# A change to a kernel

A Trainium2 kernel in raw Bass. Each change is traced through the code before it is run; then its result is given, and at the end why.

## The inputs

From the reference program:

~~~python
kernel_name = 'mk_conv_seq_d1_conv_nchw256_r2_398f8d'
_drawn_inputs = setup_inputs
def setup_inputs(seed: int=0):
    np.random.seed(seed)
    _w = jnp.asarray
    def _rec_inputs():
        import jax
        import jax.numpy as jnp
        _gk = jax.random.key(seed)
        x = -0.0002928 + 1 * jax.random.normal(jax.random.fold_in(_gk, 1), (4, 128, 32, 32), jnp.float32)
        return x
    x = _rec_inputs()
    def _L0_conv_setup():
        import jax, jax.numpy as jnp
        import numpy as np
        EPS = 1e-05
        N_GROUPS = 4
        key = jax.random.key(seed)
        ks = jax.random.split(key, 4)
        B, C, H, W = (4, 128, 32, 32)
        x = jax.random.normal(ks[0], (B, C, H, W), dtype=jnp.float32)
        gn_gamma = jnp.ones((C,), dtype=jnp.float32)
        gn_beta = jnp.zeros((C,), dtype=jnp.float32)
        w_qkv = jax.random.normal(ks[1], (3 * C, C), dtype=jnp.float32) / np.sqrt(C)
        b_qkv = jnp.zeros((3 * C,), dtype=jnp.float32)
        w_out = jax.random.normal(ks[2], (C, C), dtype=jnp.float32) / np.sqrt(C)
        b_out = jnp.zeros((C,), dtype=jnp.float32)
        return {'x': x, 'gn_gamma': gn_gamma, 'gn_beta': gn_beta, 'w_qkv': w_qkv, 'b_qkv': b_qkv, 'w_out': w_out, 'b_out': b_out}
    _L0_conv_all = _L0_conv_setup()
    _L0_conv_in = {k: v for k, v in _L0_conv_all.items() if k in ('gn_gamma', 'gn_beta', 'w_qkv', 'b_qkv', 'w_out', 'b_out')}
    del _L0_conv_all
    return {'x': x, 'L0_conv_gn_gamma': _L0_conv_in['gn_gamma'], 'L0_conv_gn_beta': _L0_conv_in['gn_beta'], 'L0_conv_w_qkv': _L0_conv_in['w_qkv'], 'L0_conv_b_qkv': _L0_conv_in['b_qkv'], 'L0_conv_w_out': _L0_conv_in['w_out'], 'L0_conv_b_out': _L0_conv_in['b_out']}
def setup_inputs(seed=0):
    import zlib
    import numpy as np
    out = dict(_drawn_inputs(seed))
    spreads = {'L0_conv_gn_gamma': (1.0, 0.2),
     'L0_conv_gn_beta': (0.0, 0.1),
     'L0_conv_b_qkv': (0.0, 0.1),
     'L0_conv_b_out': (0.0, 0.1)}
    factors = {}
    for name, (base, spread) in spreads.items():
        noise = np.random.default_rng([zlib.crc32(name.encode()), seed]).standard_normal(out[name].shape)
        drawn = base * np.exp(spread * noise) if base else spread * noise
        out[name] = jnp.asarray(drawn.astype(out[name].dtype))
    for name, factor in factors.items():
        out[name] = (out[name] * factor).astype(out[name].dtype)
    return out
~~~

## The kernel

This version passes the check below. Lines that stand in the diff are not repeated here, as marked.

~~~python
import concourse.bass as bass
from concourse import mybir
from contextlib import ExitStack
def attention_kernel(nc, x, gamma, beta, w_qkv, b_qkv, w_out, b_out, out):
    fp32 = mybir.dt.float32
    fp32r = mybir.dt.float32r
    ALU = mybir.AluOpType
    ACT = mybir.ActivationFunctionType
    AX = mybir.AxisListType
    BATCHES, C, H, W = x.shape
    N = H * W
    GROUPS = 4
    CG = C // GROUPS
    EPS = 1e-5
    SCALE = float(C) ** -0.5
    HALF = 512
    HALVES = N // HALF
    BLOCKS = N // 128
    QB = HALF // 128
    KB = HALF // 128
    PAIR = BLOCKS // QB
    PJ = 6
    K0, K1, Q0, Q1, VA, VB = range(PJ)
    RING = 4
    x_v = x.rearrange("b c h w -> b c (h w)")
    out_v = out.rearrange("b c h w -> b c (h w)")
    ctx = ExitStack()
    with ctx:
        def sb(name, shape, dt=fp32):
            return ctx.enter_context(nc.sbuf_tensor(name, shape, dt))
        def ps(name, shape):
            return ctx.enter_context(nc.psum_tensor(name, shape, fp32))
        def sem(name):
            return ctx.enter_context(nc.semaphore(name))
        xs = sb("xs", [C, BATCHES * N])
        wqkv = sb("wqkv", [128, 3, C])
        wout = sb("wout", [128, C])
        vec_rows = sb("vec_rows", [6, C])
        vecs = sb("vecs", [C, 6])
        GAMMA, BETA, BQ, BK, BV, BOUT = (vecs[:, i:i + 1] for i in range(6))
        ident = sb("ident", [128, 128])
        group_mean = sb("group_mean", [128, 128])
        minus_half = sb("minus_half", [128, BATCHES])
        wq_hi, wq_lo = sb("wq_hi", [C, C], fp32r), sb("wq_lo", [C, C], fp32r)
        wk_hi, wk_lo = sb("wk_hi", [C, C], fp32r), sb("wk_lo", [C, C], fp32r)
        wout_t = sb("wout_t", [C, C])
        wv_out = sb("wv_out", [C, C])
        bq_scaled = sb("bq_scaled", [C, 1])
        out_bias = sb("out_bias", [C, 1])
        stats = sb("stats", [C, BATCHES * HALVES, 6])
        mean_var = sb("mean_var", [C, BATCHES, 2])
        dev = sb("dev", [C, BATCHES])
        spread = sb("spread", [C, BATCHES])
        var_eps = sb("var_eps", [C, BATCHES])
        rstd = sb("rstd", [C, BATCHES])
        norm_a = sb("norm_a", [C, BATCHES])
        shift = sb("shift", [C, BATCHES])
        norm_b = sb("norm_b", [C, BATCHES])
        y = sb("y", [C, N])
        y_hi, y_lo = sb("y_hi", [C, N], fp32r), sb("y_lo", [C, N], fp32r)
        y_keys = sb("y_keys", [C, N])
        q_hi, q_lo = sb("q_hi", [C, N], fp32r), sb("q_lo", [C, N], fp32r)
        k_hi, k_lo = sb("k_hi", [C, 2 * N], fp32r), sb("k_lo", [C, 2 * N], fp32r)
        v_hi, v_lo = sb("v_hi", [128, N], fp32r), sb("v_lo", [128, N], fp32r)
        neg_max = sb("neg_max", [128, BLOCKS])
        row_sum = sb("row_sum", [128, BLOCKS])
        inv_sum = sb("inv_sum", [128, BLOCKS])
        probs = sb("probs", [128, RING, N])
        pt_hi = sb("pt_hi", [128, 2, BLOCKS, HALF], fp32r)
        pt_lo = sb("pt_lo", [128, 2, BLOCKS, HALF], fp32r)
        result = sb("result", [C, 2, HALF])
        scores = ps("scores", [128, 2, N])
# ... lines 73 to 92 stand in the diff
        s_pj = sem("projected_ready")
        s_pj_hi = sem("projection_head_ready")
        s_pj_lo = sem("projection_tail_ready")
        s_scores = sem("scores_ready")
        s_max = sem("max_ready")
        s_exp = sem("exp_ready")
        s_inv = sem("inv_sum_ready")
        s_probs = sem("probs_normalised")
        s_turned = sem("probs_turned")
        s_pt_hi = sem("turned_head_ready")
        s_pt_lo = sem("turned_tail_ready")
        s_mixed = sem("mixed_chunk_done")
        s_result = sem("result_ready")
        s_stored = [sem("stored_even"), sem("stored_odd")]
        s_pool = sem("pool_go")
        block_ctx = ctx.enter_context(nc.Block())
        def wait(eng, s, value):
            if isinstance(value, int) and value <= 0:
                return
# ... lines 112 to 120 stand in the diff
                sp.dma_start(xs[:, b * N:(b + 1) * N], x_v[b]).then_inc(s_x[b], 16)
            def store(b, g):
                sp.wait_ge(s_result, PAIR_GROUPS * b + g + 1)
                sp.dma_start(out_v[b, :, g * HALF:(g + 1) * HALF] if isinstance(b, int) else
                             out_v[bass.ds(b, 1), :, g * HALF:(g + 1) * HALF].rearrange("b c n -> (b c) n"),
                             result[:, g, :]).then_inc(s_stored[g], 16)
            with sp.Fori(0, BATCHES) as b:
                for g in range(PAIR_GROUPS):
                    store(b, g)
            for g in range(PAIR_GROUPS):
                sp.wait_ge(s_stored[g], 16 * BATCHES)
        @block_ctx.gpsimd
        def _(pool):
            pool.memset(ident[:, :], 0.0).then_inc(s_const, 1)
            pool.memset(group_mean[:, :], 0.0).then_inc(s_const, 1)
            pool.memset(minus_half[:, :], -0.5).then_inc(s_const, 1)
            pool.wait_ge(s_const, 3)
            pool.affine_select(out=ident[:, :], in_=ident[:, :], compare_op=ALU.not_equal, fill=1.0,
                               base=0, pattern=[[-1, 128]], channel_multiplier=1).then_inc(s_const, 1)
            for g in range(GROUPS):
# ... lines 141 to 153 stand in the diff
                pool.wait_ge(s_inv, BLOCKS * b + i + 1)
# ... lines 155 to 180 stand in the diff
                act.dma_start(vec_rows[row:row + rows, :],
# ... lines 182 to 208 stand in the diff
                act.activation(probs[:, i % RING, :], scores[:, i % 2, :], ACT.Exp,
                               bias=neg_max[:, i:i + 1], accum_out=row_sum[:, i:i + 1]).then_inc(s_exp, 1)
            def turned_heads(b, i):
                g = i // QB
                if i % QB == 0:
                    wait(act, s_mixed, QB * (PAIR_GROUPS * b + g - 1))
                for j in range(2):
                    act.wait_ge(s_turned, 2 * (BLOCKS * b + i) + j + 1)
                    act.activation(pt_hi[:, g, j * KB:(j + 1) * KB, i % QB * 128:(i % QB + 1) * 128],
                                   turned[:, j, :].rearrange("p (k n) -> p k n", k=KB),
                                   ACT.Copy).then_inc(s_pt_hi, 1)
            act.wait_ge(s_wt, 1)
# ... lines 221 to 256 stand in the diff
                steps(b + 1, 0, QB)
            steps(BATCHES - 1, QB, BLOCKS, last=True)
# ... lines 259 to 315 stand in the diff
                dve.tensor_reduce(neg_max[:, i:i + 1], scores[:, i % 2, :], AX.X, ALU.max,
                                  negate=True).then_inc(s_max, 1)
            def inverse_sum(b, i):
                dve.wait_ge(s_exp, BLOCKS * b + i + 1)
                dve.reciprocal(inv_sum[:, i:i + 1], row_sum[:, i:i + 1]).then_inc(s_inv, 1)
            def turned_tails(b, i):
                g = i // QB
                for j in range(2):
                    dve.wait_ge(s_pt_hi, 2 * (BLOCKS * b + i) + j + 1)
                    at = (slice(None), g, slice(j * KB, (j + 1) * KB), slice(i % QB * 128, (i % QB + 1) * 128))
                    dve.tensor_tensor(pt_lo[at], turned[:, j, :].rearrange("p (k n) -> p k n", k=KB),
                                      pt_hi[at].bitcast(fp32), ALU.subtract).then_inc(s_pt_lo, 1)
            def results(b, g):
                group = PAIR_GROUPS * b + g
                dve.wait_ge(s_mixed, QB * (group + 1))
                if not isinstance(b, int) or b >= 1:
                    dve.wait_ge(s_stored[g], 16 * b)
# ... lines 333 to 391 stand in the diff
            steps(BATCHES - 1, QB, BLOCKS, last=True)
# ... lines 393 to 418 stand in the diff
                    for j in range(KB):
                        key = ((p - VA) * KB + j) * 128
                        mm = pe.matmul(projected[:, j * 128:(j + 1) * 128], y_keys[:, key:key + 128],
                                       wv_out[:, :], start=True, stop=True)
                mm.then_inc(s_pj, 1)
            def block_scores(b, i):
                if i == 0:
                    pe.wait_ge(s_pj_lo, PJ * b + Q0 + 1)
                if i == QB:
                    pe.wait_ge(s_pj_lo, PJ * b + Q1 + 1)
                wait(pe, s_exp, BLOCKS * b + i - 1)
                query = slice(i * 128, (i + 1) * 128)
                keys = [bass.ds(b % 2 * N + h * HALF, HALF) for h in range(HALVES)]
                to = [scores[:, i % 2, h * HALF:(h + 1) * HALF] for h in range(HALVES)]
                for h in range(HALVES):
                    pe.matmul(to[h], q_hi[:, query], k_hi[:, keys[h]], start=True, stop=False)
                    pe.matmul(to[h], q_hi[:, query], k_lo[:, keys[h]], start=False, stop=False)
                for h in range(HALVES):
                    mm = pe.matmul(to[h], q_lo[:, query], k_hi[:, keys[h]], start=False, stop=True)
                mm.then_inc(s_scores, 1)
            def turn(b, i):
                pe.wait_ge(s_probs, BLOCKS * b + i + 1)
                for j in range(2):
                    wait(pe, s_pt_lo, 2 * (BLOCKS * b + i - 1) + j + 1)
                    for k in range(KB):
                        key = (j * KB + k) * 128
                        mm = pe.transpose(turned[:, j, k * 128:(k + 1) * 128],
                                          probs[:, i % RING, key:key + 128], ident[:, :])
                    mm.then_inc(s_turned, 1)
            def mix(b, g, chunk):
                group = PAIR_GROUPS * b + g
                if chunk == 0:
                    wait(pe, s_result, group)
                if chunk % 2 == 0:
                    pe.wait_ge(s_pt_lo, 2 * (QB * group + QB - 1) + chunk // 2 + 1)
                    if g == 0:
                        pe.wait_ge(s_pj_lo, PJ * b + (VA, VB)[chunk // 2] + 1)
                for k in range(PAIR * chunk, PAIR * (chunk + 1)):
                    channels = slice(k * 128, (k + 1) * 128)
                    pe.matmul(mixed[:, :], v_hi[:, channels], pt_hi[:, g, k, :], start=(k == 0), stop=False)
                    pe.matmul(mixed[:, :], v_hi[:, channels], pt_lo[:, g, k, :], start=False, stop=False)
                    mm = pe.matmul(mixed[:, :], v_lo[:, channels], pt_hi[:, g, k, :], start=False,
                                   stop=(k == BLOCKS - 1))
# ... lines 462 to 514 stand in the diff
            steps(BATCHES - 1, QB, BLOCKS, last=True)
# ... lines 516 to 525 stand in the diff
    import numpy as _np
    import concourse.bacc as _bacc
    from concourse import mybir as _mybir
    from concourse.bass_utils import run_bass_kernel_spmd as _run
    nc = _bacc.Bacc("TRN2", target_bir_lowering=False, num_devices=1)
    arrays, args = {}, []
    for name in _INS:
        a = _np.ascontiguousarray(inputs[name])
        arrays[f"in_{name}_dram"] = a
        args.append(nc.dram_tensor(f"in_{name}_dram", a.shape, _mybir.dt.from_np(a.dtype), kind="ExternalInput").ap())
    shape = inputs['x'].shape
    args.append(nc.dram_tensor("out_0_dram", shape, _mybir.dt.float32, kind="ExternalOutput").ap())
    attention_kernel(nc, *args)
    r = _run(nc, [arrays], core_ids=[0])
    return r.results[0]["out_0_dram"]
~~~

## The check

Each version is built for the chip and then run in the instruction-level simulator with its race detector on. The run must end, and the outputs must be finite and agree with the reference within bounds. A version can fail by a data race, a semaphore race, a deadlock, NaN or inf, wrong values, a read of memory that it has not written, or a refusal by the build. The simulator fills memory that was never written with NaN and refuses most reads of bytes that still belong to an earlier tile.

## Change 1, to the kernel above

~~~diff
--- before.py
+++ after.py
@@ -73,20 +73,29 @@
         turned = ps("turned", [128, 2, HALF])
         mixed = ps("mixed", [C, HALF])
         projected = ps("projected", [128, HALF])
+        FIRST_BANK = (projected, mixed, turned[:, 0, :], turned[:, 1, :])
         s_x = [sem(f"x_loaded{b}") for b in range(BATCHES)]
+        s_x_half = sem("second_half_of_first_x_loaded")
         s_w = sem("weights_loaded")
         s_vecs = sem("vectors_loaded")
         s_vecs_turned = sem("vectors_turned")
         s_vecs_ready = sem("vectors_ready")
         s_const = sem("constants_made")
-        s_stat = sem("stats_step")
-        s_gmean = sem("group_sums_ready")
+        s_step = sem("dve_step")
+        s_means = sem("channel_means_ready")
+        s_gmean = sem("group_means_ready")
+        s_spread = sem("channel_spreads_ready")
+        s_gvar = sem("group_variances_ready")
+        s_var_eps = sem("variance_eps_ready")
         s_rstd = sem("rstd_ready")
         s_norm = sem("norm_ready")
         s_wt = sem("weights_turned")
         s_wt_hi = sem("weight_heads_ready")
         s_wt_done = sem("weights_evacuated")
         s_y = sem("y_ready")
+        s_y_first = sem("half_of_first_y_ready")
+        s_y_hi_first = sem("half_of_first_y_head_ready")
+        s_y_lo_first = sem("half_of_first_y_tail_ready")
         s_y_hi = sem("y_head_ready")
         s_y_lo = sem("y_tail_ready")
         s_y_keys = sem("y_keys_ready")
@@ -112,9 +121,7 @@
             eng.wait_ge(s, value)
         @block_ctx.sync
         def _(sp):
-            for h in range(HALVES):
-                sp.dma_start(xs[:, h * HALF:(h + 1) * HALF],
-                             x_v[0, :, h * HALF:(h + 1) * HALF]).then_inc(s_x[0], 16)
+            sp.dma_start(xs[:, 0:HALF], x_v[0, :, 0:HALF]).then_inc(s_x[0], 16)
             sp.dma_start(wqkv[:, :, :], w_qkv.rearrange("(t p) c -> p t c", p=128)).then_inc(s_w, 16)
             sp.dma_start(wout[:, :], w_out).then_inc(s_w, 16)
             for b in range(1, BATCHES):
@@ -141,13 +148,11 @@
                 pool.wait_ge(s_const, 4 + g)
                 pool.memset(group_mean[g * CG:(g + 1) * CG, g * CG:(g + 1) * CG], 1.0 / CG).then_inc(s_const, 1)
             def rstd_of(lo, hi, n):
-                pool.wait_ge(s_stat, n)
+                pool.wait_ge(s_var_eps, n)
                 pool.tensor_tensor(rstd[:, lo:hi], var_eps[:, lo:hi], minus_half[:, lo:hi],
                                    ALU.pow).then_inc(s_rstd, 1)
             def y_tail(c):
-                pool.wait_ge(s_y_hi, c + 1)
-                if not isinstance(c, int) or c >= 1:
-                    pool.wait_ge(s_pj, PJ * c - PJ + Q1 + 1)
+                pool.wait_ge(s_y_hi, c)
                 pool.tensor_tensor(y_lo[:, :], y[:, :], y_hi[:, :].bitcast(fp32),
                                    ALU.subtract).then_inc(s_y_lo, 1)
             def normalise(b, i):
@@ -155,26 +160,27 @@
                 pool.sem_inc(s_pool, 1)
                 pool.tensor_scalar(probs[:, i % RING, :], probs[:, i % RING, :], inv_sum[:, i:i + 1], 1.0,
                                    ALU.mult, ALU.mult).then_inc(s_probs, 1)
-            rstd_of(0, 1, STAT_VAR_FIRST)
-            y_tail(0)
-            rstd_of(1, BATCHES, STAT_VAR_REST)
+            rstd_of(0, 1, 1)
             normalise(0, 0)
             normalise(0, 1)
-            def steps(b, lo, hi, last=False):
+            def steps(b, lo, hi, last=False, first=False):
                 for i in range(lo, hi):
+                    if i == 3:
+                        y_tail(b + 1)
                     if i + 2 < BLOCKS:
                         normalise(b, i + 2)
                     elif not last:
                         normalise(b + 1, i + 2 - BLOCKS)
-                    if i == 1:
-                        y_tail(b + 1)
-            steps(0, 0, QB)
+                    if first and i == 0:
+                        rstd_of(1, BATCHES, 2)
+            steps(0, 0, QB, first=True)
             with pool.Fori(0, BATCHES - 1) as b:
                 steps(b, QB, BLOCKS)
                 steps(b + 1, 0, QB)
             steps(BATCHES - 1, QB, BLOCKS, last=True)
         @block_ctx.scalar
         def _(act):
+            act.dma_start(xs[:, HALF:N], x_v[0, :, HALF:N]).then_inc(s_x_half, 16)
             row = 0
             for v in (gamma, beta, b_qkv, b_out):
                 rows = v.shape[0] // C
@@ -182,27 +188,27 @@
                               v.rearrange("(t c) -> t c", c=C)).then_inc(s_vecs, 16)
                 row += rows
             def y_head(c):
-                act.wait_ge(s_y, c + 1)
-                if not isinstance(c, int) or c >= 1:
-                    act.wait_ge(s_pj, PJ * c - PJ + Q1 + 1)
+                act.wait_ge(s_y, c)
+                act.wait_ge(s_pj, PJ * c - PJ + Q1 + 1)
                 act.activation(y_hi[:, :], y[:, :], ACT.Copy).then_inc(s_y_hi, 1)
             def keep_y(c):
-                act.wait_ge(s_y, c + 1)
+                wait(act, s_y, c)
                 if not isinstance(c, int) or c >= 1:
                     act.wait_ge(s_pj, PJ * c)
                 act.activation(y_keys[:, :], y[:, :], ACT.Copy).then_inc(s_y_keys, 1)
-            def projection_head(c, p):
+            def projection_head(c, p, bank=projected):
                 act.wait_ge(s_pj, PJ * c + p + 1)
+                bank = bank[:, 0:HALF]
                 if p in (K0, K1):
                     half = bass.ds(c % 2 * N + (p - K0) * HALF, HALF)
-                    act.activation(k_hi[:, half], projected[:, :], ACT.Identity, bias=BK).then_inc(s_pj_hi, 1)
+                    act.activation(k_hi[:, half], bank, ACT.Identity, bias=BK).then_inc(s_pj_hi, 1)
                 elif p in (Q0, Q1):
                     half = bass.ds((p - Q0) * HALF, HALF)
-                    act.activation(q_hi[:, half], projected[:, :], ACT.Identity,
+                    act.activation(q_hi[:, half], bank, ACT.Identity,
                                    bias=bq_scaled[:, :]).then_inc(s_pj_hi, 1)
                 else:
                     half = bass.ds((p - VA) * HALF, HALF)
-                    act.activation(v_hi[:, half], projected[:, :], ACT.Copy).then_inc(s_pj_hi, 1)
+                    act.activation(v_hi[:, half], bank, ACT.Copy).then_inc(s_pj_hi, 1)
             def exponentials(b, i):
                 act.wait_ge(s_max, BLOCKS * b + i + 1)
                 wait(act, s_turned, 2 * (BLOCKS * b + i - RING + 1))
@@ -221,36 +227,35 @@
             act.activation(wq_hi[:, :], turned[:, 0, 0:C], ACT.Copy, scale=SCALE).then_inc(s_wt_hi, 1)
             act.wait_ge(s_wt, 2)
             act.activation(wk_hi[:, :], turned[:, 1, 0:C], ACT.Copy).then_inc(s_wt_hi, 1)
-            y_head(0)
+            for h in range(HALVES):
+                half = slice(h * HALF, (h + 1) * HALF)
+                act.wait_ge(s_y_first, h + 1)
+                act.activation(y_hi[:, half], y[:, half], ACT.Copy).then_inc(s_y_hi_first, 1)
             act.wait_ge(s_wt_done, 3)
+            for p in (K0, K1, Q0, Q1):
+                projection_head(0, p, FIRST_BANK[p])
+            exponentials(0, 0)
             keep_y(0)
-            for p in (K0, K1, Q0):
-                projection_head(0, p)
-            exponentials(0, 0)
-            projection_head(0, Q1)
             exponentials(0, 1)
-            def steps(b, lo, hi, last=False):
+            def steps(b, lo, hi, last=False, first=False):
                 for i in range(lo, hi):
+                    if i == 4:
+                        projection_head(b, VB)
+                    if i == 5 and not last:
+                        projection_head(b + 1, K1)
                     turned_heads(b, i)
+                    if i == 2:
+                        projection_head(b, VA)
+                    if i in (4, 5, 7) and not last:
+                        projection_head(b + 1, {4: K0, 5: Q0, 7: Q1}[i])
                     if i + 2 < BLOCKS:
                         exponentials(b, i + 2)
                     elif not last:
                         exponentials(b + 1, i + 2 - BLOCKS)
-                    if i == 0:
+                    if i == 2:
                         y_head(b + 1)
-                    if i == 2:
-                        projection_head(b, VA)
-                    if i == 3:
-                        projection_head(b, VB)
-                    if not last:
-                        if i == 4:
-                            projection_head(b + 1, K0)
-                            projection_head(b + 1, K1)
-                        if i == 5:
-                            projection_head(b + 1, Q0)
-                            keep_y(b + 1)
-                        if i == 7:
-                            projection_head(b + 1, Q1)
+                    if i == 6 and not last:
+                        keep_y(b + 1)
             steps(0, 0, QB)
             with act.Fori(0, BATCHES - 1) as b:
                 steps(b, QB, BLOCKS)
@@ -259,57 +264,69 @@
         @block_ctx.vector
         def _(dve):
             steps_done = [0]
-            def link(ins):
+            def step(ins):
                 steps_done[0] += 1
-                ins.then_inc(s_stat, 1)
-                dve.wait_ge(s_stat, steps_done[0])
-            def channel_stats(b):
-                dve.wait_ge(s_x[b], 32 if b == 0 else 16)
-                for h in range(HALVES):
-                    link(dve.bn_stats(stats[:, b * HALVES + h, :],
-                                      xs[:, b * N + h * HALF:b * N + (h + 1) * HALF]))
-                link(dve.bn_aggr(mean_var[:, b, :], stats[:, b * HALVES:(b + 1) * HALVES, :]
-                                 .rearrange("p a k -> p (a k)")))
-            def group_norm(lo, hi, n):
-                gm, gv = projected[:, lo:hi], projected[:, 8 + lo:8 + hi]
+                ins.then_inc(s_step, 1)
+            def own_steps():
+                dve.wait_ge(s_step, steps_done[0])
+            def half_stats(b, h):
+                if b > 0:
+                    dve.wait_ge(s_x[b], 16)
+                else:
+                    dve.wait_ge((s_x[0], s_x_half)[h], 16)
+                step(dve.bn_stats(stats[:, b * HALVES + h, :],
+                                  xs[:, b * N + h * HALF:b * N + (h + 1) * HALF]))
+            def channel_stats(lo, hi):
+                own_steps()
+                for b in range(lo, hi):
+                    mm = dve.bn_aggr(mean_var[:, b, :], stats[:, b * HALVES:(b + 1) * HALVES, :]
+                                     .rearrange("p a k -> p (a k)"))
+                    mm.then_inc(s_means, 1)
+            def channel_spreads(lo, hi, n, sums):
                 dve.wait_ge(s_gmean, n)
-                link(dve.tensor_tensor(dev[:, lo:hi], mean_var[:, lo:hi, 0], gm, ALU.subtract))
-                link(dve.tensor_tensor(spread[:, lo:hi], dev[:, lo:hi], dev[:, lo:hi], ALU.mult))
-                link(dve.tensor_tensor(spread[:, lo:hi], spread[:, lo:hi], mean_var[:, lo:hi, 1], ALU.add))
-                dve.wait_ge(s_gmean, n + 1)
-                link(dve.tensor_scalar(var_eps[:, lo:hi], gv, EPS, None, ALU.add))
-                assert steps_done[0] == (STAT_VAR_FIRST if lo == 0 else STAT_VAR_REST)
-                dve.wait_ge(s_rstd, (n + 1) // 2)
-                if lo == 0:
-                    dve.wait_ge(s_vecs_turned, 1)
-                    dve.tensor_copy(vecs[:, :], mixed[:, C:C + 6]).then_inc(s_vecs_ready, 1)
-                    dve.wait_ge(s_vecs_ready, 1)
-                link(dve.tensor_scalar(norm_a[:, lo:hi], rstd[:, lo:hi], GAMMA, None, ALU.mult))
-                link(dve.tensor_tensor(shift[:, lo:hi], norm_a[:, lo:hi], gm, ALU.mult))
+                step(dve.tensor_tensor(dev[:, lo:hi], mean_var[:, lo:hi, 0], sums[:, lo:hi], ALU.subtract))
+                own_steps()
+                step(dve.tensor_tensor(spread[:, lo:hi], dev[:, lo:hi], dev[:, lo:hi], ALU.mult))
+                own_steps()
+                dve.tensor_tensor(spread[:, lo:hi], spread[:, lo:hi], mean_var[:, lo:hi, 1],
+                                  ALU.add).then_inc(s_spread, 1)
+            def variances(lo, hi, n, sums):
+                dve.wait_ge(s_gvar, n)
+                dve.tensor_scalar(var_eps[:, lo:hi], sums[:, 8 + lo:8 + hi], EPS, None,
+                                  ALU.add).then_inc(s_var_eps, 1)
+            def coefficients(lo, hi, n, sums):
+                dve.wait_ge(s_rstd, n)
+                step(dve.tensor_scalar(norm_a[:, lo:hi], rstd[:, lo:hi], GAMMA, None, ALU.mult))
+                own_steps()
+                step(dve.tensor_tensor(shift[:, lo:hi], norm_a[:, lo:hi], sums[:, lo:hi], ALU.mult))
+                own_steps()
                 dve.tensor_scalar(norm_b[:, lo:hi], shift[:, lo:hi], -1.0, BETA,
                                   ALU.mult, ALU.add).then_inc(s_norm, 1)
-                dve.wait_ge(s_norm, (n + 1) // 2)
+                dve.wait_ge(s_norm, n)
             def normalised(c, source):
-                if not isinstance(c, int) or c >= 1:
-                    dve.wait_ge(s_y_lo, c)
-                    dve.wait_ge(s_y_keys, c)
+                if isinstance(c, int) and c == 1:
+                    dve.wait_ge(s_y_lo_first, HALVES)
+                else:
+                    dve.wait_ge(s_y_lo, c - 1)
+                dve.wait_ge(s_y_keys, c)
                 dve.tensor_scalar(y[:, :], xs[:, bass.ds(source * N, N)], norm_a[:, bass.ds(source, 1)],
                                   norm_b[:, bass.ds(source, 1)], ALU.mult, ALU.add).then_inc(s_y, 1)
-            def projection_tail(c, p):
+            def projection_tail(c, p, bank=projected):
                 dve.wait_ge(s_pj_hi, PJ * c + p + 1)
+                bank = bank[:, 0:HALF]
                 if p in (K0, K1):
                     half = bass.ds(c % 2 * N + (p - K0) * HALF, HALF)
-                    dve.scalar_tensor_tensor(out=k_lo[:, half], in0=projected[:, :], scalar=BK,
+                    dve.scalar_tensor_tensor(out=k_lo[:, half], in0=bank, scalar=BK,
                                              in1=k_hi[:, half].bitcast(fp32), op0=ALU.add,
                                              op1=ALU.subtract).then_inc(s_pj_lo, 1)
                 elif p in (Q0, Q1):
                     half = bass.ds((p - Q0) * HALF, HALF)
-                    dve.scalar_tensor_tensor(out=q_lo[:, half], in0=projected[:, :], scalar=bq_scaled[:, :],
+                    dve.scalar_tensor_tensor(out=q_lo[:, half], in0=bank, scalar=bq_scaled[:, :],
                                              in1=q_hi[:, half].bitcast(fp32), op0=ALU.add,
                                              op1=ALU.subtract).then_inc(s_pj_lo, 1)
                 else:
                     half = bass.ds((p - VA) * HALF, HALF)
-                    dve.tensor_tensor(v_lo[:, half], projected[:, :], v_hi[:, half].bitcast(fp32),
+                    dve.tensor_tensor(v_lo[:, half], bank, v_hi[:, half].bitcast(fp32),
                                       ALU.subtract).then_inc(s_pj_lo, 1)
             def maximum(b, i):
                 dve.wait_ge(s_scores, BLOCKS * b + i + 1)
@@ -333,59 +350,80 @@
                 dve.scalar_tensor_tensor(out=result[:, g, :], in0=mixed[:, :], scalar=out_bias[:, :],
                                          in1=xs[:, bass.ds(b * N + g * HALF, HALF)], op0=ALU.add,
                                          op1=ALU.add).then_inc(s_result, 1)
-            channel_stats(0)
-            group_norm(0, 1, 1)
-            normalised(0, 0)
+            half_stats(0, 0)
+            half_stats(0, 1)
+            channel_stats(0, 1)
+            dve.wait_ge(s_vecs_turned, 1)
+            dve.tensor_copy(vecs[:, :], scores[:, 0, 0:6]).then_inc(s_vecs_ready, 1)
+            channel_spreads(0, 1, 1, projected)
             dve.wait_ge(s_wt_hi, 1)
             dve.scalar_tensor_tensor(out=wq_lo[:, :], in0=turned[:, 0, 0:C], scalar=SCALE,
                                      in1=wq_hi[:, :].bitcast(fp32), op0=ALU.mult,
                                      op1=ALU.subtract).then_inc(s_wt_done, 1)
+            variances(0, 1, 1, projected)
             dve.wait_ge(s_wt_hi, 2)
             dve.tensor_tensor(wk_lo[:, :], turned[:, 1, 0:C], wk_hi[:, :].bitcast(fp32),
                               ALU.subtract).then_inc(s_wt_done, 1)
+            dve.wait_ge(s_vecs_ready, 1)
             dve.tensor_scalar(bq_scaled[:, :], BQ, SCALE, None, ALU.mult).then_inc(s_wt_done, 1)
             dve.wait_ge(s_wt, 3)
             dve.tensor_copy(wout_t[:, :], mixed[:, 0:C]).then_inc(s_wt_done, 1)
-            for p in (K0, K1, Q0):
-                projection_tail(0, p)
+            coefficients(0, 1, 1, projected)
+            for h in range(HALVES):
+                half = slice(h * HALF, (h + 1) * HALF)
+                dve.tensor_scalar(y[:, half], xs[:, half], norm_a[:, 0:1], norm_b[:, 0:1],
+                                  ALU.mult, ALU.add).then_inc(s_y_first, 1)
+            for h in range(HALVES):
+                half = slice(h * HALF, (h + 1) * HALF)
+                dve.wait_ge(s_y_hi_first, h + 1)
+                dve.tensor_tensor(y_lo[:, half], y[:, half], y_hi[:, half].bitcast(fp32),
+                                  ALU.subtract).then_inc(s_y_lo_first, 1)
+            half_stats(1, 0)
+            projection_tail(0, K0, FIRST_BANK[K0])
+            projection_tail(0, K1, FIRST_BANK[K1])
+            projection_tail(0, Q0, FIRST_BANK[Q0])
+            projection_tail(0, Q1, FIRST_BANK[Q1])
+            half_stats(1, 1)
+            half_stats(2, 0)
+            maximum(0, 0)
             dve.wait_ge(s_wt, 4)
             dve.tensor_copy(wv_out[:, :], scores[:, 1, 0:C]).then_inc(s_wt_done, 1)
             dve.tensor_tensor(out_bias[:, :], scores[:, 1, C:C + 1], BOUT, ALU.add).then_inc(s_wt_done, 1)
-            maximum(0, 0)
-            projection_tail(0, Q1)
             inverse_sum(0, 0)
+            half_stats(2, 1)
             maximum(0, 1)
-            for b in range(1, BATCHES):
-                channel_stats(b)
+            half_stats(3, 0)
             inverse_sum(0, 1)
-            group_norm(1, BATCHES, 3)
-            def steps(b, lo, hi, last=False):
+            half_stats(3, 1)
+            channel_stats(1, BATCHES)
+            def steps(b, lo, hi, last=False, first=False):
                 for i in range(lo, hi):
                     ahead = (b, i + 2) if i + 2 < BLOCKS else (b + 1, i + 2 - BLOCKS)
+                    if i == 4:
+                        projection_tail(b, VB)
+                    if i == 5 and not last:
+                        projection_tail(b + 1, K1)
                     if i + 2 < BLOCKS or not last:
                         maximum(*ahead)
                     turned_tails(b, i)
+                    if i == 2:
+                        projection_tail(b, VA)
+                    if i in (4, 5, 7) and not last:
+                        projection_tail(b + 1, {4: K0, 5: Q0, 7: Q1}[i])
                     if i + 2 < BLOCKS or not last:
                         inverse_sum(*ahead)
-                    if i == 0:
+                    if first and i == 0:
+                        channel_spreads(1, BATCHES, 2, mixed)
+                        variances(1, BATCHES, 2, mixed)
+                    if first and i == 1:
+                        coefficients(1, BATCHES, 2, mixed)
+                    if i == 2:
                         normalised(b + 1, (b + 1) % BATCHES)
-                    if i == 2:
-                        projection_tail(b, VA)
-                    if i == 3:
-                        projection_tail(b, VB)
-                        if not isinstance(b, int) or b >= 1:
-                            results(b - 1, 1)
-                    if not last:
-                        if i == 4:
-                            projection_tail(b + 1, K0)
-                            projection_tail(b + 1, K1)
-                        if i == 5:
-                            projection_tail(b + 1, Q0)
-                        if i == 7:
-                            projection_tail(b + 1, Q1)
+                    if i == 3 and not first:
+                        results(b - 1, 1)
                     if i == 7:
                         results(b, 0)
-            steps(0, 0, QB)
+            steps(0, 0, QB, first=True)
             with dve.Fori(0, BATCHES - 1) as b:
                 steps(b, QB, BLOCKS)
                 steps(b + 1, 0, QB)
@@ -393,26 +431,28 @@
             results(BATCHES - 1, 1)
         @block_ctx.tensor
         def _(pe):
-            def group_sums(lo, hi, stat_mean, stat_var):
-                pe.wait_ge(s_stat, stat_mean)
-                pe.matmul(projected[:, lo:hi], group_mean[:, :], mean_var[:, lo:hi, 0],
+            def group_means(lo, hi, sums):
+                pe.wait_ge(s_means, hi)
+                pe.matmul(sums[:, lo:hi], group_mean[:, :], mean_var[:, lo:hi, 0],
                           start=True, stop=True).then_inc(s_gmean, 1)
-                pe.wait_ge(s_stat, stat_var)
-                pe.matmul(projected[:, 8 + lo:8 + hi], group_mean[:, :], spread[:, lo:hi],
-                          start=True, stop=True).then_inc(s_gmean, 1)
+            def group_variances(lo, hi, n, sums):
+                pe.wait_ge(s_spread, n)
+                pe.matmul(sums[:, 8 + lo:8 + hi], group_mean[:, :], spread[:, lo:hi],
+                          start=True, stop=True).then_inc(s_gvar, 1)
             def split_product(to, w_hi, w_lo, m_hi, m_lo):
                 pe.matmul(to, w_hi, m_hi, start=True, stop=False)
                 pe.matmul(to, w_hi, m_lo, start=False, stop=False)
                 return pe.matmul(to, w_lo, m_hi, start=False, stop=True)
-            def projection(c, p):
-                wait(pe, s_pj_lo, PJ * c + p)
-                if p == K0:
-                    pe.wait_ge(s_y_lo, c + 1)
+            def projection(c, p, bank=projected):
+                if bank is projected:
+                    wait(pe, s_pj_lo, PJ * c + p)
+                if p == K0 and not isinstance(c, int):
+                    pe.wait_ge(s_y_lo, c)
                 if p in (K0, K1, Q0, Q1):
                     h = (p - K0) % 2
                     w_hi, w_lo = (wk_hi, wk_lo) if p in (K0, K1) else (wq_hi, wq_lo)
                     half = slice(h * HALF, (h + 1) * HALF)
-                    mm = split_product(projected[:, :], w_hi[:, :], w_lo[:, :], y_hi[:, half], y_lo[:, half])
+                    mm = split_product(bank[:, 0:HALF], w_hi[:, :], w_lo[:, :], y_hi[:, half], y_lo[:, half])
                 else:
                     if p == VA:
                         pe.wait_ge(s_y_keys, c + 1)
@@ -462,53 +502,49 @@
                 mm.then_inc(s_mixed, 1)
             pe.wait_ge(s_const, 4 + GROUPS)
             pe.wait_ge(s_vecs, 64)
-            pe.transpose(mixed[:, C:C + 6], vec_rows[:, :], ident[0:6, 0:6]).then_inc(s_vecs_turned, 1)
+            pe.transpose(scores[:, 0, 0:6], vec_rows[:, :], ident[0:6, 0:6]).then_inc(s_vecs_turned, 1)
+            group_means(0, 1, projected)
             pe.wait_ge(s_w, 32)
             pe.transpose(turned[:, 0, 0:C], wqkv[:, 0, :], ident[:, :]).then_inc(s_wt, 1)
             pe.transpose(turned[:, 1, 0:C], wqkv[:, 1, :], ident[:, :]).then_inc(s_wt, 1)
             pe.transpose(mixed[:, 0:C], wout[:, :], ident[:, :]).then_inc(s_wt, 1)
-            group_sums(0, 1, STAT_MEAN_FIRST, STAT_VAR_FIRST - 1)
+            group_variances(0, 1, 1, projected)
             pe.wait_ge(s_norm, 1)
-            pe.wait_ge(s_wt_done, 2)
-            projection(0, K0)
-            projection(0, K1)
             pe.wait_ge(s_wt_done, 4)
+            pe.wait_ge(s_y_lo_first, 1)
+            projection(0, K0, FIRST_BANK[K0])
+            pe.wait_ge(s_y_lo_first, 2)
+            for p in (K1, Q0, Q1):
+                projection(0, p, FIRST_BANK[p])
             pe.matmul(scores[:, 1, 0:C], wqkv[:, 2, :], wout_t[:, :], start=True, stop=True)
             pe.matmul(scores[:, 1, C:C + 1], wout_t[:, :], BV, start=True, stop=True).then_inc(s_wt, 1)
-            projection(0, Q0)
             block_scores(0, 0)
-            projection(0, Q1)
             pe.wait_ge(s_wt_done, 6)
             block_scores(0, 1)
-            pe.wait_ge(s_pj_lo, Q1 + 1)
-            group_sums(1, BATCHES, STAT_MEAN_REST, STAT_VAR_REST - 1)
-            def steps(b, lo, hi, last=False):
+            def steps(b, lo, hi, last=False, first=False):
                 for i in range(lo, hi):
+                    if first and i == 0:
+                        group_means(1, BATCHES, mixed)
                     if i + 2 < BLOCKS:
                         block_scores(b, i + 2)
                     elif not last:
                         block_scores(b + 1, i + 2 - BLOCKS)
-                    if i == 4 and not last:
-                        projection(b + 1, K0)
                     turn(b, i)
+                    if first and i == 0:
+                        group_variances(1, BATCHES, 2, mixed)
                     if i == 2:
-                        if isinstance(b, int) and b == 0:
-                            pe.wait_ge(s_norm, 2)
                         projection(b, VA)
+                    if i in (4, 5, 7) and not last:
+                        projection(b + 1, {4: K0, 5: Q0, 7: Q1}[i])
                     if i >= QB:
                         mix(b, 0, i - QB)
-                    elif not isinstance(b, int) or b >= 1:
+                    elif not first:
                         mix(b - 1, 1, i)
                     if i == 3:
                         projection(b, VB)
-                    if not last:
-                        if i == 4:
-                            projection(b + 1, K1)
-                        if i == 5:
-                            projection(b + 1, Q0)
-                        if i == 7:
-                            projection(b + 1, Q1)
-            steps(0, 0, QB)
+                    if i == 4 and not last:
+                        projection(b + 1, K1)
+            steps(0, 0, QB, first=True)
             with pe.Fori(0, BATCHES - 1) as b:
                 steps(b, QB, BLOCKS)
                 steps(b + 1, 0, QB)
@@ -516,10 +552,6 @@
             for chunk in range(QB):
                 mix(BATCHES - 1, 1, chunk)
 PAIR_GROUPS = 2
-STAT_MEAN_FIRST = 3
-STAT_VAR_FIRST = STAT_MEAN_FIRST + 4
-STAT_MEAN_REST = STAT_VAR_FIRST + 2 + 3 * 3
-STAT_VAR_REST = STAT_MEAN_REST + 4
 _INS = ['x', 'L0_conv_gn_gamma', 'L0_conv_gn_beta', 'L0_conv_w_qkv', 'L0_conv_b_qkv', 'L0_conv_w_out',
         'L0_conv_b_out']
 def kernel(**inputs):
~~~

### Trace

**1. The hunks, in order.**
- Setup: adds `FIRST_BANK` and semaphores `s_x_half`, `s_step`, `s_means`, `s_spread`, `s_gvar`, `s_var_eps`, `s_y_first`, `s_y_hi_first`, `s_y_lo_first`; drops `s_stat`.
- Sync: loads half of x0; ACT loads the other half.
- Pool: `y_tail(0)` goes, later `y_tail` loses its `s_pj` wait and moves to i=3; `rstd_of` waits on `s_var_eps`.
- ACT: first y head in halves; banks passed to `projection_head`; heads, `y_head` and `keep_y` moved.
- DVE: statistics split up, `vecs` from `scores[:, 0, 0:6]`, first y and y_lo in halves, tails moved.
- PE: group sums split, second set in `mixed`; four first projections in four banks; `s_norm` 2 and `s_pj_lo` 4 waits removed; projections reordered.
- Constants removed with their uses.

**2. x0 and first statistics.** `half_stats(0,0)` waits `s_x[0]` 16 and `half_stats(0,1)` waits `s_x_half` 16; each semaphore has one DMA, so 16 means all landed. `own_steps` waits `s_step` 2 before `bn_aggr`. `s_means` becomes 1, PE writes `projected[:, 0:1]`, and `s_gmean` 1 releases `dev`. `spread` is rewritten only after a further `own_steps`. PE waits `s_spread` 1, writes column 8, and `s_gvar` 1 releases `var_eps`. DVE has finished its `dev` read of that bank by then. Pool waits `s_var_eps` 1; `minus_half` was covered by `s_const` 3. These accesses are all ordered.

**3. vecs in its new place.** PE transposes into scores bank 0 and DVE waits `s_vecs_turned`. Could `block_scores(0,0)` overwrite it early? DVE waits `s_vecs_ready` before `bq_scaled`, the third `s_wt_done`, and PE waits `s_wt_done` 4. That also orders BK, BV and GAMMA for their readers.

**4. First y.** `coefficients` ends in a wait on `s_norm` 1, so norm_a and norm_b are readable. ACT waits `s_y_first` h+1, DVE waits `s_y_hi_first` h+1, and PE waits `s_y_lo_first` 1 for K0 (half 0), then 2 for K1, Q0, Q1. `keep_y(0)` does not wait on `s_y`, since `wait(act, s_y, 0)` returns. ACT has already passed `s_y_first` 2, which covers the read.

**5. Four first banks.** `bank is projected` is false for K1, Q0, Q1, so they skip the `s_pj_lo` wait.
- projected: coefficient reads end before `s_norm` 1.
- mixed: the wout transpose is read by the fourth `s_wt_done`.
- turned 0 and 1: ACT reads precede wq_lo and wk_lo, `s_wt_done` 1 and 2.

The PE waits cover all four. PSUM is scores 4 + turned 2 + mixed 1 + projected 1 = 8 banks, so these are distinct. Slicing `[:, 0:HALF]` gives [128, 512] for the handles and for `turned[:, j, :]` alike.

**6. Who frees these banks?** `group_means(1, 4, mixed)` needs the K1 tail done: `block_scores(0,0)` waited `s_pj_lo` 3. `turn(0,0)` writes turned 0, also freed by `s_pj_lo` 3. For turned 1, `turn` waits `s_pt_lo` at 0, which is no wait. Is Q1's tail done? `turn` waits `s_probs` 1, set after Pool's wait on `s_inv` 1, from `inverse_sum(0,0)`, which DVE issues after `projection_tail(0,Q1)`. The Trainium skill's PSUM page says VectorE's queue is strict FIFO, and the VectorE page says the next op that is not held may start earlier, so FIFO issue alone is thin. Between them stand `maximum(0,0)`, a wait on PE, two copies and step instructions. The preceding PE wait `s_means` 4 follows `own_steps` on steps issued after the tail too. In-order completion on one engine is also what counted semaphores such as `s_pj_lo` rest on, so this order holds, though without a direct wait.

**7. Second group sums.** DVE steps before `channel_stats(1,4)`: 2 + 2 + 2 + 6 = 12, waited whole. Three aggregations bring `s_means` to 4. `s_gmean` reaches 2, `s_spread` 2, `s_gvar` 2, `s_var_eps` 2, `s_rstd` 2, `s_norm` 2.

Cycle? PE at i=0: means, `block_scores(0,2)`, `turn(0,0)`, variances. DVE at i=0: `maximum(0,2)`, tails 0, `inverse_sum(0,2)`, spreads, variances. The inverse needs exp 2, which ACT issues after `turned_heads(0,0)`. Pool makes rstd after `normalise(0,2)`, released by that inverse. No cycle.

First `mix(0,0,0)` overwrites mixed at i=4 with the `s_norm` wait removed. It waits `s_pt_lo` 7, made by `turned_tails(0,3)`, issued after DVE's wait on `s_norm` 2 at i=1. That closes the removed wait.

**8. Removed `s_pj_lo` 4 on PE.** It guarded group sums in projected; they now use mixed. The next use of projected, VA at i=2, waits `s_pj_lo` 4.

**9. y for c=1, 2, 4.** `normalised(1)` waits `s_y_lo_first` 2 and `s_y_keys` 1. `normalised(2)` waits `s_y_lo` 1 and `s_y_keys` 2. `normalised(4)` waits 3 and 4; keep_y ran for 0..3, giving 4. `y_head(c)` waits `s_y` c and `s_pj` 6c-2, which is Q1 of c-1. `y_tail` lost that wait, but `s_y_hi` c carries it. The first y increments neither `s_y` nor `s_y_hi`, so counts c agree. K0 for loop values waits `s_y_lo` c.

**10. Loop order, b=1.** PE: VA i=2, VB i=3, next K0 and K1 i=4, Q0 i=5, Q1 i=7. ACT and DVE take VA i=2, VB at the start of i=4, K0 in i=4, K1 at the start of i=5, Q0 i=5, Q1 i=7: the same order. K0 needs `s_pj_lo` 12, VB's tail, which DVE does before `maximum(b,6)`. K0 needs `s_y_lo` 2: DVE and ACT finish y and y_hi at the end of i=2, Pool at i=3 before `normalise(b,5)`, which only `turn(5)` needs.

`mix(1,0,0)` waits `s_result` 2 and DVE does `results(0,1)` at i=3; it waits `s_mixed` 8, PE's `mix(0,1,3)`. K1 follows that mix and needs only K0's tail. `block_scores(b+1,0)` at i=6 needs Q0's tail from i=5. No ring of waits appears.

**11. Overwrites.** VA's head writes v half 0 after chunks 0 and 1 of the previous mix; VB follows chunk 3. Q1's head follows a PE projection issued after `block_scores(b,7)`. `keep_y(b+1)` waits `s_pj` 6(b+1), so VB has read y_keys. K has two slots.

**12. Last batch.** `last=True` skips next projections and keep_y; VB runs at i=4 on PE's i=3 work. Stores are unchanged and `s_result` still reaches 8.

**13. Weighing.** No failing step was found. The riskiest access is Q1's bank, turned 1, overwritten by `turn(0,0)`; `pe.wait_ge(s_probs, BLOCKS * b + i + 1)` with `pe.wait_ge(s_means, hi)` closes it through DVE order. Should it break, it would be a data race. The forecast is a pass.

Verdict before the run: it passes the check (chance of passing: 86 in 100).

### Result

The version passed the check.

## Why change 1 passed

A near version failed with a data race:

~~~text
PsumBankConflict: PSUM bank conflict (core 0): DVE READ(mixed) and the earlier PE WRITE(mixed) both use PSUM bank 6, partitions 0-31, and nothing orders them: the earlier instruction is PE instruction #5 and engine DVE is only synchronized with PE instructions through #1.
Prior Instruction I-905 :  PE Matmult out=[dt.float32@mixed_set:[[512, 128], [1, 128]]] in=[dt.float32@ident_set:[[128, 128], [1, 128]], dt.float32@wout_set:[[128, 128], [1, 128]]] start_tensor_calc=True stop_tensor_calc=True is_transpose=True tile_size=(128, 128) tile_position=(0, 0)  update:S[weights_turned]++1
[cut]
~~~

From that version to this one:

~~~diff
--- before.py
+++ after.py
@@ -355,5 +355,5 @@
             channel_stats(0, 1)
             dve.wait_ge(s_vecs_turned, 1)
-            dve.tensor_copy(vecs[:, :], mixed[:, C:C + 6]).then_inc(s_vecs_ready, 1)
+            dve.tensor_copy(vecs[:, :], scores[:, 0, 0:6]).then_inc(s_vecs_ready, 1)
             channel_spreads(0, 1, 1, projected)
             dve.wait_ge(s_wt_hi, 1)
@@ -503,5 +503,5 @@
             pe.wait_ge(s_const, 4 + GROUPS)
             pe.wait_ge(s_vecs, 64)
-            pe.transpose(mixed[:, C:C + 6], vec_rows[:, :], ident[0:6, 0:6]).then_inc(s_vecs_turned, 1)
+            pe.transpose(scores[:, 0, 0:6], vec_rows[:, :], ident[0:6, 0:6]).then_inc(s_vecs_turned, 1)
             group_means(0, 1, projected)
             pe.wait_ge(s_w, 32)
~~~

The place most easily broken is the vectors' landing spot. This change moves DVE's copy of the turned vectors to just after `channel_stats(0, 1)`, where its only PE wait is `dve.wait_ge(s_vecs_turned, 1)`, the completion of PE's first instruction. PE then issues a group-mean matmul, two weight transposes and, fifth, the `wout` transpose into `mixed[:, 0:C]`.

In the near version the copy read `mixed[:, C:C + 6]`. The columns were disjoint but the bank was the same. The message says so: bank 6, PE instruction #5, DVE synchronised only through #1. The PSUM page of the Trainium skill gives the rule: guard by bank and quadrant, not by address.

Before the change the same copy from `mixed` came after DVE's waits for both group sums, issued on PE after the `wout` transpose, so it was ordered.

Here both lines use `scores[:, 0, 0:6]`, a bank PE next writes in `block_scores(0, 0)`. DVE's `dve.wait_ge(s_vecs_ready, 1)` precedes `bq_scaled`, the third `s_wt_done` increment, and PE passes `pe.wait_ge(s_wt_done, 4)` first. The copy is therefore complete before that bank is rewritten. The simulator reported no conflict; a chip run is not run.

The trace in hindsight. The forecast was right. Step 3 decided it: it asked whether `block_scores(0,0)` could overwrite the vectors early and closed that with `s_vecs_ready` and `s_wt_done` 4. It did not say why `mixed` would have been unsafe there, which the near run shows. Step 6 is false in one phrase: "two copies"; between Q1's tail and `inverse_sum(0,0)` stand one `tensor_copy` into `wv_out` and one `tensor_tensor` add into `out_bias`. Its conclusion on turned 1 stands. The other recounted values hold: 12 DVE steps, `s_means` 4, `s_pt_lo` 7, `s_pj_lo` 12, `s_result` 8. The pass settles for the simulator step 6's doubt about turned 1 having no direct wait. No step rested on left-out lines.

To carry over. When a PSUM read is moved earlier on its engine, list every PE write to the same bank issued after the one it waits for, disjoint columns included, and find the wait that orders each.
